# A change to a kernel

A Trainium2 kernel in raw Bass. Each change is traced through the code before it is run; then its result is given, and at the end why.

## The inputs

From the reference program:

~~~python
kernel_name = 'mk_vit_tower_d1_tok_img768_r4_b8002a'
~~~

The reference program's inputs, by name, type and shape:

~~~text
x: float32 [32, 3, 96, 96]
L0_tok_ln1_g: float32 [768]
L0_tok_ln1_b: float32 [768]
L0_tok_W: float32 [768, 192]
L0_tok_b: float32 [192]
L0_tok_ln2_g: float32 [192]
L0_tok_ln2_b: float32 [192]
L0_tok_cls_token: float32 [192]
L0_tok_pos_embed: float32 [1, 37, 192]
L0_attn_W_lin: float32 [576, 192]
L0_attn_b_lin: float32 [576]
L0_attn_conv_w: float32 [576, 1, 3]
L0_attn_conv_b: float32 [576]
L0_attn_W_out: float32 [192, 192]
L0_attn_b_out: float32 [192]
L0_attn_h_param: float32 [2, 192, 512]
L0_attn_win_b: float32 [1, 192, 1]
L0_attn_alphas: float32 [1, 192, 1]
L0_attn_Bmat: float32 [2, 1, 192, 1]
L0_ffn_input_ids: int32 [1, 512]
L0_ffn_gate_w: float32 [192, 8]
L0_ffn_gate_bias: float32 [8]
L0_ffn_w1: float32 [8, 192, 768]
L0_ffn_w2: float32 [8, 768, 192]
L0_ffn_w3: float32 [8, 192, 768]
L0_ffn_w1s: float32 [192, 768]
L0_ffn_w2s: float32 [768, 192]
L0_ffn_w3s: float32 [192, 768]
~~~

## The kernel

This version passes the check below. Parts that the changes do not touch are left out, as marked.

~~~python
from contextlib import ExitStack
import concourse.bass as bass
from concourse import mybir
ALU = mybir.AluOpType
ACT = mybir.ActivationFunctionType
F32 = mybir.dt.float32
F16 = mybir.dt.float16
I32 = mybir.dt.int32
AX = mybir.AxisListType
P = 128
B = 32
HB = 2
BH = B // HB
L = 37
LT = P // BH
TH = -(-L // LT)
LP = TH * LT
TILES = HB * TH
COLS = LP * BH
REAL = L * BH
PD = 768
FC = PD // P
D = 192
DT = D - P
ORDER = 2
PE_LAGS = (5, 11)
CB = REAL // 2
E = 8
I = 768
IC = I // P
EPS = 1e-5
# ... lines 32 to 35 left out
NX = E + 1
HI = I // 2
ROUTED = (TOPK * B * L + E * (P - 1)) // P
NT = TILES + ROUTED
GROUP = 8
GROUPS = (ROUTED - 2) // GROUP
assert TILES % 2 == 0 and ROUTED == GROUP * GROUPS + 2
ROW = 4 * P
XW = ROW // 2 + 1
SLOT = 6 * I + 2 * IC * D
W2_AT = 6 * I
# ... lines 47 to 53 stand in the diff
T_FULL, T_TILE = T_DOWN + TILES * E, T_DOWN + TILES * E + TILES
# ... lines 55 to 61 stand in the diff
            return ctx.enter_context(nc.sbuf_tensor(name, shape, dt))
        def sem(name):
            return ctx.enter_context(nc.semaphore(name))
        ps = ctx.enter_context(nc.psum_tensor("ps", [P, 8, 512], F32))
        ps_tok = ps[:, 0:6, :].rearrange("p (a b) (h n) -> p a (b h) n", a=HB, h=2)
        ps_flat = ps[:, :, :].rearrange("p b n -> p (b n)")
        def psum16(bank, n):
            return ps[:, bank, 0:n // 2].bitcast(F16)
        def cut(tensor, dt=F32):
            at = [0]
            def take(*shape, dtype=F32):
                n = 1
                for k in shape:
                    n *= k
                words = n // 2 if dtype == F16 else n
                view = tensor[:, at[0]:at[0] + words]
                at[0] += words
                assert at[0] <= tensor.shape[1], (at[0], tensor.shape)
                if dtype == F16:
                    view = view.bitcast(F16)
                if len(shape) == 1:
                    return view
                names = "abcd"[:len(shape)]
                return view.rearrange(f"p ({' '.join(names)}) -> p {' '.join(names)}", **dict(zip(names, shape)))
            return take
        id_sb = sb("id_sb", [P, P])
        id16 = sb("id16", [P, P], F16)
        ones = sb("ones", [P, P])
        y_at = sb("y_at", [P, 4, 1], I32)
        g1_sb = sb("g1_sb", [P, FC])
        b1_sb = sb("b1_sb", [P, FC])
        rows_sb = sb("rows_sb", [P, 4, D])
        cls_sb = sb("cls_sb", [BH, D])
        chan = [sb("chan_m_sb", [P, NCH]), sb("chan_t_sb", [P, NCH])]
        hp = [sb("hp_m_sb", [P, ORDER, L]), sb("hp_t_sb", [P, ORDER, L])]
        habs = [sb("habs_m", [P, ORDER, L]), sb("habs_t", [P, ORDER, L])]
        win = [sb("win_m", [P, L]), sb("win_t", [P, L])]
        hrec = sb("hrec", [P, ORDER, L])
        h0 = [sb("h0_m", [P, ORDER]), sb("h0_t", [P, ORDER])]
        step_sb = sb("step_sb", [P, L])
        gate = [sb("gate_m_sb", [P, E]), sb("gate_t_sb", [P, E])]
        gateb_sb = sb("gateb_sb", [P, E])
        stat = sb("stat", [P, TILES, 2, 6])
# ... lines 105 to 111 stand in the diff
        sums = sb("sums", [P, ORDER, TILES])
        gs = sb("gs", [P, 14, TILES * E])
        gr = sb("gr", [P, 4, TILES])
        tab = sb("tab", [P, NTAB])
        upper_sb = sb("upper_sb", [P, P])
        run = sb("run", [P, TILES + 1, E])
        tiles_of = sb("tiles_of", [P, E])
        first_tile = sb("first_tile", [P, E + 1])
        counts = sb("counts", [P, 2, TILES * E])
        scratch = sb("scratch", [P, ROUTED * E])
# ... lines 122 to 129 left out
        LATE = 3
        take = cut(slots[:, (NX - LATE) * SLOT // 2:])
        u = [take(HB, COLS), take(1, COLS)]
        v = [take(HB, COLS), take(1, COLS)]
        z = [take(HB, COLS), take(1, COLS)]
        x = [[take(HB, COLS), take(1, COLS)] for _ in range(ORDER)]
        y = z
        x_at = (NX - LATE) * SLOT // 2 + 9 * COLS
        x_tok = [slots[:, x_at + 3 * COLS * i:x_at + 3 * COLS * (i + 1)].rearrange("p (t n) -> p t n", t=TILES) for i in range(ORDER)]
        u_flat = u_tok[:, :, :].rearrange("p t n -> p (t n)")
        soft = [[u_flat[:, 0:HB * COLS].rearrange("p (h n) -> p h n", h=HB),
# ... lines 141 to 147 stand in the diff
        gathered = slots[:, 0:TILES * TOPK * D].rearrange("p (t k n) -> p t k n", t=TILES, k=TOPK)
        front = sb("front", [P, 8832])
        take = cut(front)
        w_sb = take(FC, D)
# ... lines 152 to 158 stand in the diff
        diag = [take(2, PE_LAGS[0], P)]
        diag.append(cut(front)(2, PE_LAGS[1], P))
        take = cut(front)
        xr_words = take(TILES, XW)
        xs_words = take(2, XW)
        rows16 = front[:, 0:(TILES + 2) * XW].bitcast(F16).rearrange("p (t n) -> p t n", n=2 * XW)
        xr = rows16[:, 0:TILES, :]
        xs = rows16[:, TILES:, :]
        xT = take(2, 4, P, dtype=F16)
        sg = take(2, HI)
        uc = take(2, HI)
        hid = take(2, HI)
        hhl = take(2, 2, HI, dtype=F16)
        hT = take(2, 2, 2 * HI, dtype=F16)
        ybuf = take(2, D)
# ... lines 174 to 180 stand in the diff
            hi_split lo_split x_turned x_copied up_done silu_done clip_done h_ready hi_done lo_done h_turned ha_copied
# ... lines 182 to 188 stand in the diff
         hi_split, lo_split, x_turned, x_copied, up_done, silu_done, clip_done, h_ready, hi_done, lo_done, h_turned, ha_copied,
         hb_copied, down_done, y_copied, summed, id16_set, diag_ready, v_base, conv_ready, s_turned, h0_ready) = S.values()
        s_x = [sem(f"s_x{j}") for j in range(KEPT)]
        s_w = [sem(f"s_w{r}") for r in range(RING)]
        s_xs = [sem(f"s_xs{j}") for j in range(2)]
        s_y = [sem(f"s_y{j}") for j in range(2)]
        s_gather = [sem(f"s_gather{t}") for t in range(TILES)]
        block = ctx.enter_context(nc.Block())
        small = [(w_sb, w_in), (id_sb[:, :], ident), (g1_sb[:, :], g1), (b1_sb[:, :], b1), (rows_sb[:, :, :], rows),
                 (chan[0][:, :], chan_m), (chan[1][:, :], chan_t), (hp[0][:, :, :], hp_m), (hp[1][:, :, :], hp_t),
                 (step_sb[:, :], steps)]
        later = [(pos_sb, pos), (cls_sb[:, :], cls), (wlin[0], wlin_m), (wlin[1], wlin_t),
# ... lines 201 to 206 left out
        def half(hb):
            return slice(64 * hb, 64 * hb + 64)
# ... lines 209 to 215 left out
        def at_least(eng, s, value):
            if not isinstance(value, int) or value > 0:
                eng.wait_ge(s, value)
        def load_chunk(eng, c):
# ... lines 220 to 222 left out
                eng.wait_ge(lo_split, c - RING + 1)
            src = (w1, w3)[q] if q < 2 else w2
            if q < 2:
                eng.dma_start(stage[:, r, 0:I], src[e, 0:P, :]).then_inc(s_w[r], 16)
                for hb in range(HB):
                    eng.dma_start(stage[half(hb), r, I:2 * I], src[e, P:D, :]).then_inc(s_w[r], 16)
            else:
                eng.dma_start(stage[:, r, 0:IC * D].rearrange("p (c n) -> p c n", c=IC),
                             src[e].rearrange("(c p) n -> p c n", p=P)).then_inc(s_w[r], 16)
        @block.sync
# ... lines 233 to 253 stand in the diff
                    sp.wait_ge(blank_set, 2)
                    sp.dma_start(x_rows.rearrange("(s p) n -> p s n", p=P), blank).then_inc(rows_cleared, 16)
            sp.wait_ge(s_scatter, 16 * TILES * TOPK)
            def load_x(s, par):
                sp.dma_start(xs_words[:, par, :], x_rows[bass.ts(s - TILES, P), :]).then_inc(s_xs[par], 16)
            def tiles(s0, n):
                for i in range(n):
                    sp.wait_ge(at_copied, s0 + i - TILES + 1)
                    load_x(s0 + i + 2, i % 2)
# ... lines 263 to 265 left out
            with sp.Fori(1, GROUPS) as q:
                tiles(q * GROUP + TILES, GROUP)
            for par in range(2):
                sp.wait_ge(s_y[par], 8 * ROUTED)
            for t in range(TILES):
                n = min(LT, L - (t % TH) * LT) * BH
                sp.dma_start(gathered[0:n, t, :, :],
                             y_rows[0:TOPK * TILES * P, :].rearrange("(k t p) n -> p t k n", k=TOPK, t=TILES)[0:n, t, :, :]).then_inc(s_gather[t], 16)
            for hb in range(HB):
                for j in range(TH):
                    n = min(LT, L - j * LT)
                    sp.wait_ge(summed, hb * TH + j + 1)
                    sp.dma_start(out[hb * BH:(hb + 1) * BH, j * LT:j * LT + n, :].rearrange("b l e -> l b e"),
                                 h_tok[0:n * BH, hb * TH + j, :]).then_inc(s_out, 16)
            sp.wait_ge(s_out, 16 * TILES)
        @block.gpsimd
        def _(pool):
            chain = [0]
            def link(ins):
                chain[0] += 1
                ins.then_inc(pool_c, 1)
                pool.wait_ge(pool_c, chain[0])
            pool.memset(ones[:, :], 1.0).then_inc(ones_set, 1)
            pool.memset(blank, 0.0).then_inc(blank_set, 1)
            pool.wait_ge(s_front, NFRONT)
            pool.tensor_copy(id16[:, :], id_sb[:, :]).then_inc(id16_set, 1)
# ... lines 292 to 295 left out
            link(pool.tensor_tensor(cls_sb[:, :], cls_sb[:, :], pos_sb[0:BH, 0, :], ALU.add))
            pool.tensor_tensor(pos_sb[:, :, :], pos_sb[:, :, :],
                               rows_sb[:, 2:3, :].to_broadcast([P, TH, D]), ALU.add).then_inc(pos_ready, 1)
            pool.wait_ge(pos_ready, 1)
            pool.tensor_tensor(wout[0][:, 0:P], wout[0][:, 0:P], id_sb[:, :], ALU.add).then_inc(wout_ready, 1)
            pool.wait_ge(wout_ready, 1)
            pool.tensor_tensor(wout[1][0:64, P:D], wout[1][0:64, P:D], id_sb[0:64, 0:64], ALU.add).then_inc(wout_ready, 1)
            pool.wait_ge(wout_ready, 2)
            pool.tensor_tensor(wout[1][64:P, P:D], wout[1][64:P, P:D], id_sb[64:P, 64:P], ALU.add).then_inc(wout_ready, 1)
# ... lines 305 to 322 left out
            pool.wait_ge(xlo_ready, 2 * HB)
# ... lines 324 to 329 left out
            link(pool.tensor_scalar(xr_words[:, :, XW - 1], xr_words[:, :, XW - 1], float(TILES * P), None, ALU.add))
# ... lines 331 to 352 left out
        def _(act):
            chain = [0]
            def link(ins):
                chain[0] += 1
                ins.then_inc(act_c, 1)
                act.wait_ge(act_c, chain[0])
# ... lines 359 to 362 left out
            def split_high(n):
                for c in range(done[0], done[0] + n):
                    e, q = divmod(c, CHUNKS)
                    r = c % RING
                    loaded(act, c)
                    if c == BLANK_IN * CHUNKS:
                        act.wait_ge(rows_cleared, 16)
                    w = weights(e, q)
                    if q < 2:
                        act.activation(w[:, 0:3:2, :], stage[:, r, :].rearrange("p (a n) -> p a n", a=2), ACT.Copy).then_inc(hi_split, 1)
                    else:
                        act.activation(w[:, 0, :], stage[:, r, 0:IC * D], ACT.Copy).then_inc(hi_split, 1)
                done[0] += n
# ... lines 376 to 396 stand in the diff
            def copy_uT(n, m, t):
                for hb in range(HB):
                    act.wait_ge(uT_ready, 2 * n + hb + 1)
                    act.activation(m[:, hb, :], ps_flat[:, hb * 2048:hb * 2048 + COLS], ACT.Copy).then_inc(u_ready, 1)
                    act.activation(t[half(hb), 0, :], ps_flat[half(hb), hb * 2048 + 1024:hb * 2048 + 1024 + COLS], ACT.Copy).then_inc(u_ready, 1)
            copy_uT(0, u[0], u[1])
            k = 0
            for n, (part, dst) in enumerate(((0, x[0]), (1, x[1]), (2, v))):
                if n:
                    split_high(1)
                    act.wait_ge(taps_done, 2 * n)
                for m in range(2):
                    for hb in range(HB if m == 0 else 1):
                        for s in range(2):
                            act.wait_ge(zps_ready, k + 1)
                            act.activation(z[m][:, hb, s * SPLIT:(s + 1) * SPLIT], ps[:, 5 + k % 3, 0:SPLIT], ACT.Identity,
                                           bias=chan[m][:, C_BLIN + part:C_BLIN + part + 1]).then_inc(z_copied, 1)
                            k += 1
                act.wait_ge(z_copied, k)
# ... lines 416 to 418 left out
            def exps(i):
                act.wait_ge(nmx_ready, i + 1)
                for t in range(TILES):
                    act.activation(x_tok[i][:, t, :], ps_tok[:, t // TH, t % TH, 0:D], ACT.Exp, bias=mx[:, i, t:t + 1],
                                   accum_out=sums[:, i, t:t + 1]).then_inc(exp_done, 1)
            def scale_rows(i):
                act.wait_ge(rec_ready, i + 1)
                for t in range(TILES):
                    act.activation(x_tok[i][:, t, :], x_tok[i][:, t, :], ACT.Copy, scale=sums[:, i, t:t + 1]).then_inc(soft_ready, 1)
            def copy_back(i):
                for r in range(4):
                    act.wait_ge(s_turned, 4 * i + r + 1)
                    to = soft[i][0][:, r, :] if r < 2 else soft[i][1][half(r - 2), 0, :]
                    src = ps_flat[:, 3072:3072 + COLS] if r < 2 else ps_flat[half(r - 2), 3072:3072 + COLS]
                    act.activation(to, src, ACT.Copy).then_inc(s_copied, 1)
# ... lines 434 to 443 left out
            sqrt(3)
            for hb in range(HB):
                ts = slice(hb * TH, (hb + 1) * TH)
                act.wait_ge(utok_ready, TILES + (hb + 1) * TH)
                act.activation(xr[:, ts, 0:P], u_tok[:, ts, 0:P], ACT.Copy).then_inc(xhi_ready, 1)
                for r in range(2):
                    ins = act.activation(xr[:, ts, P + r * DT:P + (r + 1) * DT], u_tok[:, ts, P:D], ACT.Copy)
                    if r:
                        ins.then_inc(xhi_ready, 1)
            copy_uT(1, u[0], u[1])
            def silu(s, hh):
                k = 2 * s + hh
                act.wait_ge(up_done, k + 1)
                at_least(act, h_ready, k - 1)
                act.activation(sg[:, hh, :], ps[:, hh, 0:HI], ACT.Silu).then_inc(silu_done, 1)
            def high(s, hh):
                k = 2 * s + hh
                act.wait_ge(h_ready, k + 1)
                at_least(act, h_turned, k - 1)
                act.activation(hhl[:, hh, 0, :], hid[:, hh, :], ACT.Copy).then_inc(hi_done, 1)
            def copy_x(s, par):
                act.wait_ge(x_turned, s + 1)
                at_least(act, up_done, 2 * s - 2)
                act.activation(xT[:, par, :, :].rearrange("p a n -> p (a n)"), psum16(6, ROW), ACT.Copy).then_inc(x_copied, 1)
            def copy_hb(s, par):
                act.wait_ge(h_turned, 2 * s + 2)
                at_least(act, down_done, s - 1)
                act.activation(hT[:, par, 1, :], psum16(5, 2 * HI), ACT.Copy).then_inc(hb_copied, 1)
            def tiles(s0, n, last=False):
                for i in range(n):
# ... lines 474 to 478 left out
                    if not (last and i == n - 1):
# ... lines 480 to 499 left out
                    split_high(1)
            with act.Fori(0, GROUPS) as q:
                tiles(q * GROUP + TILES, GROUP)
            tiles(NT - 2, 2, last=True)
            copy_hb(NT - 1, 1)
        @block.vector
        def _(dve):
            chain = [0]
            def link(ins):
# ... lines 509 to 531 stand in the diff
                link(dve.reciprocal(rstd[:, t0:t0 + TH], std[:, t0:t0 + TH]))
            dve.wait_ge(s_small, NSMALL)
            dve.wait_ge(ones_set, 1)
            for c in range(FC):
                dve.tensor_scalar(wg_sb[:, c, :], w_sb[:, c, :], g1_sb[:, c:c + 1], None, ALU.mult).then_inc(wg_ready, 1)
                dve.tensor_scalar(b1_wide[:, c, :], ones[:, :], b1_sb[:, c:c + 1], None, ALU.mult).then_inc(wg_ready, 1)
            dve.wait_ge(win_exp, 2)
            for k in range(2):
# ... lines 540 to 569 stand in the diff
                norm_scale(hb, 1)
                for t in range(t0, t0 + TH):
                    link(dve.tensor_scalar(h_tok[:, t, :], u_tok[:, t, :], mv[:, t, 0:1], rstd[:, t:t + 1], ALU.subtract, ALU.mult))
                link(dve.tensor_tensor(h_tok[:, ts, :], h_tok[:, ts, :], rows_sb[:, 1:2, :].to_broadcast([P, TH, D]), ALU.mult))
# ... lines 574 to 580 stand in the diff
                norm_scale(hb, 2)
                for t in range(t0, t0 + TH):
                    dve.tensor_scalar(u_tok[:, t, :], h_tok[:, t, :], mv[:, t, 0:1], rstd[:, t:t + 1], ALU.subtract, ALU.mult).then_inc(utok_ready, 1)
                dve.wait_ge(utok_ready, t0 + TH)
                link(dve.tensor_tensor(h_tok[:, ts, :], h_tok[:, ts, :], rows_sb[:, 3:4, :].to_broadcast([P, TH, D]), ALU.add))
            def row_max(i):
                dve.wait_ge(xT_ready, i + 1)
                link(dve.tensor_reduce(mx[:, i, :].rearrange("p (h t) -> p h t", h=HB), ps_tok[:, :, 0:TH, 0:D], AX.X, ALU.max))
                dve.tensor_scalar(mx[:, i, :], mx[:, i, :], -1.0, None, ALU.mult).then_inc(nmx_ready, 1)
            def row_scale(i):
                dve.wait_ge(exp_done, TILES * (i + 1))
                dve.reciprocal(sums[:, i, :], sums[:, i, :]).then_inc(rec_ready, 1)
            for n, (part, dst) in enumerate(((0, x[0]), (1, x[1]), (2, v))):
                dve.wait_ge(tap2_ready, 2 * n + 2)
                for m in range(2):
                    for back in (1, 2):
                        o = back * BH
                        tap = chan[m][:, C_TAP + 3 * part + 2 - back:C_TAP + 3 * part + 3 - back]
                        ins = dve.scalar_tensor_tensor(out=dst[m][:, :, o:], in0=z[m][:, :, 0:COLS - o], scalar=tap,
                                                       in1=dst[m][:, :, o:], op0=ALU.mult, op1=ALU.add)
                        if back == 1:
                            link(ins)
                        else:
                            ins.then_inc(taps_done, 1)
# ... lines 605 to 607 left out
                if part == 2:
                    for m in range(2):
                        dve.tensor_tensor(v[m][:, :, :], v[m][:, :, :], u[m][:, :, :], ALU.add).then_inc(v_base, 1)
# ... lines 611 to 613 left out
            for i in range(ORDER):
# ... lines 615 to 617 left out
                for j in range(first, L):
# ... lines 619 to 621 left out
                    for m in range(2):
                        if j == first:
                            link(dve.tensor_scalar(y[m][:, :, o:REAL], v[m][:, :, 0:REAL - o], hp[m][:, i, j:j + 1], None, ALU.mult))
                        else:
                            link(dve.scalar_tensor_tensor(out=y[m][:, :, o:REAL], in0=v[m][:, :, 0:REAL - o], scalar=hp[m][:, i, j:j + 1],
                                                          in1=y[m][:, :, o:REAL], op0=ALU.mult, op1=ALU.add))
                dve.wait_ge(conv_ready, i + 1)
                dve.wait_ge(s_copied, 4 * (i + 1))
                for m in range(2):
                    n = HB if m == 0 else 1
                    both = y[m][:, :, 0:REAL].rearrange("p h (b c) -> p h b c", b=2)
                    link(dve.tensor_tensor(both, both, ps[:, 4 * m:4 * m + 2 * n, 0:CB].rearrange("p (h b) c -> p h b c", h=n), ALU.add))
                    link(dve.tensor_tensor(y[m][:, :, 0:REAL], y[m][:, :, 0:REAL], soft[i][m][:, :, 0:REAL], ALU.mult))
                    dve.tensor_tensor(v[m][:, :, 0:REAL], v[m][:, :, 0:REAL], y[m][:, :, 0:REAL], ALU.add).then_inc(v_ready, 1)
                dve.wait_ge(v_ready, 2 * (i + 1))
            for hb in range(HB):
                t0 = hb * TH
# ... lines 639 to 645 stand in the diff
                for t in range(t0, t0 + TH):
                    dve.tensor_scalar(u_tok[:, t, :], h_tok[:, t, :], mv[:, t, 0:1], rstd[:, t:t + 1], ALU.subtract, ALU.mult).then_inc(utok_ready, 1)
            for hb in range(HB):
                ts = slice(hb * TH, (hb + 1) * TH)
                dve.wait_ge(xhi_ready, 2 * (hb + 1))
                dve.tensor_tensor(xr[:, ts, 2 * P:3 * P], u_tok[:, ts, 0:P], xr[:, ts, 0:P], ALU.subtract).then_inc(xlo_ready, 1)
                for r in range(2):
                    ins = dve.tensor_tensor(xr[:, ts, 3 * P + r * DT:3 * P + (r + 1) * DT], u_tok[:, ts, P:D],
                                            xr[:, ts, P:P + DT], ALU.subtract)
                    if r:
                        ins.then_inc(xlo_ready, 1)
            dve.wait_ge(gate_ps, 1)
            G = gs
            link(dve.tensor_copy(G[:, 6, :].rearrange("p (h n) -> p h n", h=HB), ps[:, 4:6, 0:TH * E]))
            link(dve.tensor_scalar(G[:, 7, :], G[:, 6, :], -1.0, None, ALU.mult))
            dve.tensor_tensor(G[:, 0, :], G[:, 6, :], G[:, 7, :], ALU.max).then_inc(g1s, 1)
            dve.wait_ge(gexp, 1)
            dve.tensor_scalar(G[:, 2, :], G[:, 1, :], 1.0, None, ALU.add).then_inc(g2s, 1)
# ... lines 664 to 666 left out
            link(dve.tensor_tensor(G[:, 8, :], G[:, 8, :], G[:, 9, :], ALU.add))
            link(dve.reciprocal(G[:, 8, :], G[:, 8, :]))
            link(dve.tensor_tensor(G[:, 8, :], G[:, 8, :], G[:, 1, :], ALU.mult))
            dve.wait_ge(gln, 1)
            link(dve.tensor_tensor(G[:, 3, :], G[:, 3, :], G[:, 9, :], ALU.max))
            link(dve.tensor_tensor(G[:, 3, :], G[:, 3, :], G[:, 8, :], ALU.mult))
            dve.scalar_tensor_tensor(out=G[:, 4, :], in0=G[:, 6, :], scalar=0.0, in1=G[:, 3, :], op0=ALU.max, op1=ALU.add).then_inc(g3s, 1)
            def v3(k):
                return G[:, k, :].rearrange("p (t e) -> p t e", e=E)
            def over(k):
                return gr[:, k, :].rearrange("p (t a) -> p t a", a=1).to_broadcast([P, TILES, E])
            def largest(k):
                if k == 0:
                    dve.wait_ge(gsq, 1)
                    link(dve.tensor_tensor(v3(6), v3(5), gateb_sb[:, :].rearrange("p (a e) -> p a e", a=1).to_broadcast([P, TILES, E]), ALU.add))
                link(dve.tensor_reduce(gr[:, k, :], v3(6), AX.X, ALU.max))
                link(dve.tensor_tensor(v3(7), v3(6), over(k), ALU.is_equal))
                link(dve.tensor_tensor(G[:, 7, :], G[:, 7, :], tab[:, T_DOWN:T_DOWN + TILES * E], ALU.mult))
                link(dve.tensor_reduce(gr[:, 2, :], v3(7), AX.X, ALU.max))
                link(dve.tensor_tensor(v3(10 + k), v3(7), over(2), ALU.is_equal))
                if k == 0:
                    link(dve.scalar_tensor_tensor(out=G[:, 6, :], in0=G[:, 10, :], scalar=-1e30, in1=G[:, 6, :], op0=ALU.mult, op1=ALU.add))
            def chosen():
                real = tab[:, T_REAL:T_REAL + TILES].rearrange("p (t a) -> p t a", a=1).to_broadcast([P, TILES, E])
                for k in range(TOPK):
                    link(dve.tensor_tensor(v3(10 + k), v3(10 + k), real, ALU.mult))
                dve.tensor_tensor(G[:, 12, :], G[:, 10, :], G[:, 11, :], ALU.add).then_inc(m_ready, 1)
            def copy_counts():
                dve.wait_ge(pre_ready, 1)
                dve.tensor_copy(counts[:, :, :], ps[:, 7, 0:2 * TILES * E].rearrange("p (k n) -> p k n", k=2)).then_inc(pre_copied, 1)
# ... lines 697 to 734 left out
            def clip(s, hh):
                dve.wait_ge(up_done, 2 * s + hh + 1)
                dve.tensor_scalar(uc[:, hh, :], ps[:, 2 + hh, 0:HI], LIMIT, -LIMIT, ALU.min, ALU.max).then_inc(clip_done, 1)
            def hidden(s, hh):
# ... lines 739 to 742 left out
                dve.scalar_tensor_tensor(out=hid[:, hh, :], in0=sg[:, hh, :], scalar=SILU_LIMIT, in1=uc[:, hh, :],
                                         op0=ALU.min, op1=ALU.mult).then_inc(h_ready, 1)
# ... lines 745 to 748 left out
            def copy_ha(s, par):
                dve.wait_ge(h_turned, 2 * s + 1)
                at_least(dve, down_done, s - 1)
                dve.tensor_copy(hT[:, par, 0, :], psum16(4, 2 * HI)).then_inc(ha_copied, 1)
            def add_y(s):
                dve.wait_ge(down_done, s + 1)
                dve.tensor_tensor(h_tok[:, s, :], h_tok[:, s, :], ps[:, 7, 0:D], ALU.add).then_inc(y_copied, 1)
            def copy_y(s, par, n_stored):
                dve.wait_ge(down_done, s + 1)
                at_least(dve, s_y[par], n_stored)
                dve.tensor_copy(ybuf[:, par, :], ps[:, 7, 0:D]).then_inc(y_copied, 1)
# ... lines 760 to 789 left out
            for t in range(TILES):
                n = min(LT, L - (t % TH) * LT) * BH
                dve.wait_ge(s_gather[t], 16)
                for k in range(TOPK):
                    ins = dve.scalar_tensor_tensor(out=h_tok[0:n, t, :], in0=gathered[0:n, t, k, :], scalar=wk[0:n, k, t:t + 1],
                                                   in1=h_tok[0:n, t, :], op0=ALU.mult, op1=ALU.add)
                    if k == TOPK - 1:
                        ins.then_inc(summed, 1)
                    else:
                        link(ins)
        @block.tensor
        def _(pe):
            def mm(o, lhsT, rhs, first, last):
                return pe.matmul(o, lhsT, rhs, start=first, stop=last, skip_group_check=True)
            pe.wait_ge(s_small, NSMALL)
# ... lines 805 to 822 stand in the diff
                    return pe.transpose(ps_flat[0:DT, o:o + P], src[:, t, P:D], id_sb[:, :])
                return pe.transpose(ps_flat[:, o:o + P], src[:, t, D - P:D], id_sb[:, :])
            def transpose_u(n):
                for hb in range(HB):
                    for j in range(TH):
                        t = hb * TH + j
                        pe.wait_ge(utok_ready, n * TILES + t + 1)
                        o = hb * 2048 + j * P
                        pe.transpose(ps_flat[:, o:o + P], u_tok[:, t, 0:P], id_sb[:, :])
                        last = transpose_tail(hb, o + 1024, t)
                    last.then_inc(uT_ready, 1)
            pe.wait_ge(s_front, NFRONT)
            pe.wait_ge(emb_read, TILES)
            transpose_u(0)
            pe.wait_ge(u_ready, 4)
            k = 0
            def project(part):
                nonlocal k
                c0 = part * D
                for m in range(2):
                    for hb in range(HB if m == 0 else 1):
                        for s in range(2):
                            if k >= 3:
                                pe.wait_ge(z_copied, k - 2)
                            cs = slice(s * SPLIT, (s + 1) * SPLIT)
                            if m == 0:
                                o = ps[:, 5 + k % 3, 0:SPLIT]
                                mm(o, wlin[0][:, c0:c0 + P], u[0][:, hb, cs], True, False)
                                last = mm(o, wlin[1][half(hb), c0:c0 + P], u[1][half(hb), 0, cs], False, True)
                            else:
                                for h in range(HB):
                                    o = ps[half(h), 5 + k % 3, 0:SPLIT]
                                    mm(o, wlin[0][:, c0 + P:c0 + D], u[0][:, h, cs], True, False)
                                    last = mm(o, wlin[1][half(h), c0 + P:c0 + D], u[1][half(h), 0, cs], False, True)
                            last.then_inc(zps_ready, 1)
                            k += 1
            def to_tokens(i):
                for t in range(TILES):
                    hb, j = divmod(t, TH)
                    cs = slice(j * P, (j + 1) * P)
                    pe.transpose(ps_tok[:, hb, j, 0:P], x[i][0][:, hb, cs], id_sb[:, :])
                    last = pe.transpose(ps_tok[:, hb, j, P:D], x[i][1][half(hb), 0, cs], id_sb[half(hb), half(hb)])
                last.then_inc(xT_ready, 1)
            def to_channels(i):
                pe.wait_ge(soft_ready, (i + 1) * TILES)
                for r in range(4):
                    at_least(pe, s_copied, 4 * i + r)
                    for j in range(TH):
                        t = (r % 2) * TH + j
                        o = 3072 + j * P
                        if r < 2:
                            last = pe.transpose(ps_flat[:, o:o + P], x_tok[i][:, t, 0:P], id_sb[:, :])
                        else:
                            last = transpose_tail(r - 2, o, t, x_tok[i])
                    last.then_inc(s_turned, 1)
            def long_conv(i):
                pe.wait_ge(diag_ready, 2 * sum(PE_LAGS[0:i + 1]))
                for a in range(3):
                    m, hb = divmod(a, HB)
                    for j in range(PE_LAGS[i]):
                        for b in range(2):
                            lo, hi = max(j * BH, b * CB), (b + 1) * CB
                            last = mm(ps[:, 2 * a + b, lo - b * CB:CB], diag[i][:, m, j, :], v[m][:, hb, lo - j * BH:hi - j * BH],
                                      j == 0, j == PE_LAGS[i] - 1)
                last.then_inc(conv_ready, 1)
# ... lines 888 to 891 left out
            pe.wait_ge(z_copied, k)
# ... lines 893 to 905 left out
            for t in range(TILES):
# ... lines 907 to 909 left out
                mm(ps_tok[:, t // TH, t % TH, 0:D], v[1][half(hb), 0, cs], wout[1][half(hb), :], False, True).then_inc(o_ready, 1)
            pe.wait_ge(var_ready, 8)
            transpose_u(1)
            pe.wait_ge(u_ready, 8)
            for t in range(TILES):
# ... lines 915 to 917 left out
                last = mm(ps[:, 4 + hb, j * E:(j + 1) * E], u[1][half(hb), 0, cs], gate[1][half(hb), :], False, True)
            last.then_inc(gate_ps, 1)
            def count():
# ... lines 921 to 923 left out
                mm(ps[:, 7, n8:2 * n8], ones[:, :], gs[:, 12, :], True, True).then_inc(pre_ready, 1)
            def turn_x(s, rows):
                at_least(pe, x_copied, s)
                for a in range(4):
                    last = pe.transpose(psum16(6, ROW)[:, a * P:(a + 1) * P], rows[:, a * P:(a + 1) * P], id16[:, :])
                last.then_inc(x_turned, 1)
            def up(s, par, hh, place):
                pe.wait_ge(x_copied, s + 1)
                at_least(pe, h_ready, 2 * s + hh - 1)
                for n in range(2):
                    for i, (a, b) in enumerate(((0, 0), (0, 1), (2, 0), (1, 2), (3, 2))):
                        at = place + (n * 3 * I + b * I + hh * HI)
                        last = mm(ps[:, 2 * n + hh, 0:HI], xT[:, par, a, :], w16[:, bass.ds(at, HI)], i == 0, i == 4)
                last.then_inc(up_done, 1)
            def turn_h(s, hh):
# ... lines 939 to 941 left out
                for a in range(2 * IC // 2):
                    last = pe.transpose(psum16(4 + hh, 2 * HI)[:, a * P:(a + 1) * P],
                                        hhl[:, hh, :, :].rearrange("p a n -> p (a n)")[:, a * P:(a + 1) * P], id16[:, :])
                last.then_inc(h_turned, 1)
            def down(s, par, place):
# ... lines 947 to 949 left out
                for c in range(IC):
                    hh, i = divmod(c, IC // 2)
                    for a, b in ((0, 0), (0, 1), (1, 0)):
                        at = place + (W2_AT + b * IC * D + c * D)
                        last = mm(ps[:, 7, 0:D], hT[:, par, hh, a * HI + i * P:a * HI + (i + 1) * P], w16[:, bass.ds(at, D)],
                                  c == 0 and a == b == 0, c == IC - 1 and a == 1)
                last.then_inc(down_done, 1)
# ... lines 957 to 985 left out
            def tiles(s0, n, loads, first=False, last=False):
                here = place_of(s0)
                before = 0 if first else place_of(s0 - 1)
                for i in range(n):
# ... lines 990 to 993 left out
                    if not (last and i == n - 1):
# ... lines 995 to 1003 left out
            tiles(NT - 2, 2, ROUTED // 2, last=True)
            turn_h(NT - 1, 1)
            down(NT - 1, 1, place_of(NT - 1))
def kernel(**inputs):
# ... lines 1008 to 1012 left out
    def tiles(m):
        n = m.shape[2]
        padded = np.zeros((HB, LP, BH, n), f32)
        padded[:, :m.shape[1]] = m.reshape(HB, BH, m.shape[1], n).transpose(0, 2, 1, 3)
        return padded.reshape(TILES, P, n)
# ... lines 1018 to 1020 left out
        return np.ascontiguousarray(m[:P]), np.concatenate([m[P:], m[P:]])
    patches = a["x"].reshape(B, 3, 6, 16, 6, 16).transpose(0, 2, 4, 3, 5, 1).reshape(B, 36, PD)
    patches = np.concatenate([np.zeros((B, 1, PD), f32), patches], axis=1)
    xtok = tiles(patches)
    pos = np.zeros((LP, D), f32)
    pos[:L] = a["L0_tok_pos_embed"][0]
    chan = np.concatenate([a["L0_attn_b_lin"].reshape(3, D).T,
                           a["L0_attn_conv_w"].reshape(3, D, 3).transpose(1, 0, 2).reshape(D, 9),
                           a["L0_attn_conv_b"].reshape(3, D).T, a["L0_attn_alphas"].reshape(D, 1),
# ... lines 1030 to 1036 stand in the diff
        "w_in": a["L0_tok_W"].reshape(FC, P, D).transpose(1, 0, 2),
        "g1": a["L0_tok_ln1_g"].reshape(FC, P).T,
        "b1": a["L0_tok_ln1_b"].reshape(FC, P).T,
        "rows": wide(np.stack([a["L0_tok_b"], a["L0_tok_ln2_g"], a["L0_tok_ln2_b"], a["L0_attn_b_out"]])),
        "cls": np.broadcast_to(a["L0_tok_cls_token"], (BH, D)),
    }
    ins["wlin_m"], ins["wlin_t"] = split(a["L0_attn_W_lin"].T)
    ins["chan_m"], ins["chan_t"] = split(chan)
    ins["hp_m"], ins["hp_t"] = split(a["L0_attn_h_param"].transpose(1, 0, 2)[:, :, :L])
    ins["wout_m"], ins["wout_t"] = split(a["L0_attn_W_out"].T)
    ins["gate_m"], ins["gate_t"] = split(a["L0_ffn_gate_w"])
    ins["gate_b"] = wide(a["L0_ffn_gate_bias"])
    table = np.zeros((P, NTAB), f32)
    where = np.arange(P)[:, None] // BH + LT * (np.arange(TILES)[None, :] % TH)
    table[:, T_REAL:T_REAL + TILES] = where < L
# ... lines 1052 to 1055 left out
    ins["tables"] = table
    ins["upper"] = np.triu(np.ones((P, P), f32), 1)
    for n in ("w1", "w3", "w2"):
        ins[n] = np.concatenate([a["L0_ffn_" + n + "s"][None], a["L0_ffn_" + n]])
    nc = bacc.Bacc("TRN2", target_bir_lowering=False, num_devices=1)
    arrays, args = {}, []
    for name, m in ins.items():
        arrays["in_" + name] = np.ascontiguousarray(m)
        args.append(nc.dram_tensor("in_" + name, m.shape, F32, kind="ExternalInput").ap())
    args.append(nc.dram_tensor("out_0", (B, L, D), F32, kind="ExternalOutput").ap())
    build(nc, *args)
    r = run_bass_kernel_spmd(nc, [arrays], core_ids=[0])
    return r.results[0]["out_0"]
~~~

## The check

Each version is built for the chip and then run in the instruction-level simulator with its race detector on. The run must end, and the outputs must be finite and agree with the reference within bounds. A version can fail by a data race, a semaphore race, a deadlock, NaN or inf, wrong values, a read of memory that it has not written, or a refusal by the build. The simulator fills memory that was never written with NaN and refuses most reads of bytes that still belong to an earlier tile.

## Change 1, to the kernel above

~~~diff
--- before.py
+++ after.py
@@ -47,7 +47,8 @@
 CHUNKS = 3
 CHUNK = 2 * I
 RING = 3
-KEPT = 5
+KEPT = 7
+TURNED = 4
 C_BLIN, C_TAP, C_CONVB, C_ALPHA, C_WINB, C_BMAT = 0, 3, 12, 15, 16, 17
 NCH = C_BMAT + ORDER
 T_REAL, T_DOWN = 0, TILES
@@ -55,7 +56,7 @@
 T_ID = T_TILE + ROUTED
 T_PAD = T_ID + TILES
 NTAB = T_PAD + ROUTED
-def build(nc, xtok, xfeat, pos, ident, steps, w_in, g1, b1, rows, cls, wlin_m, wlin_t, chan_m, chan_t,
+def build(nc, xtok, pos, ident, steps, w_in, g1, b1, rows, cls, wlin_m, wlin_t, chan_m, chan_t,
           hp_m, hp_t, wout_m, wout_t, gate_m, gate_t, gate_b, tables, upper, w1, w3, w2, out):
     with ExitStack() as ctx:
         def sb(name, shape, dt=F32):
@@ -105,7 +106,6 @@
         mv = sb("mv", [P, TILES, 2])
         std = sb("std", [P, TILES])
         rstd = sb("rstd", [P, TILES])
-        nmr = sb("nmr", [P, TILES])
         h_tok = sb("h_tok", [P, TILES, D])
         u_tok = sb("u_tok", [P, TILES, D])
         mx = sb("mx", [P, ORDER, TILES])
@@ -141,7 +141,7 @@
                  u_flat[:, HB * COLS:].rearrange("p (h n) -> p h n", h=1)], x[0]]
         take = cut(slots[:, (NX - LATE) * SLOT // 2 + 3 * COLS:])
         xt = take(KEPT, PD)
-        xf = take(KEPT, FC, P)
+        xf = take(TURNED, FC, P)
         BLANK_IN = NX - LATE - 2
         blank = slots[:, BLANK_IN * SLOT // 2:BLANK_IN * SLOT // 2 + ROUTED * XW].rearrange("p (s n) -> p s n", s=ROUTED)
         assert ROUTED * XW <= SLOT
@@ -152,7 +152,6 @@
         wg_sb = take(FC, D)
         b1_wide = take(FC, P)
         pos_sb = take(TH, D)
-        colsum = take(D)
         shift = take(D)
         wlin = [take(3 * D), take(3 * D)]
         wout = [take(D), take(D)]
@@ -174,7 +173,7 @@
         x_rows = nc.dram_tensor("x_rows", [ROUTED * P, XW], F32).ap()
         y_rows = nc.dram_tensor("y_rows", [(TOPK * TILES + ROUTED) * P, D], F32).ap()
         names = """s_small s_front s_out ones_set dve_c act_c pool_c wg_ready win_exp hw_ready habs_ready hsum_ready
-            cols_ready emb_ready emb_read var_ready std_ready utok_ready uT_ready u_ready zps_ready z_copied
+            xf_turned xf_copied shift_ps shift_set wc_ready cols_ready emb_ready emb_read var_ready std_ready utok_ready uT_ready u_ready zps_ready z_copied
             tap2_ready taps_done xT_ready exp_done rec_ready soft_ready sT_ready s_copied v_ready
             wout_ready o_ready gate_ps gexp gln gsq g1s g2s g3s pos_ready nmx_ready
             blank_set at_copied rows_cleared stats_done xhi_ready xlo_ready m_ready pre_ready pre_copied slots_ready place_ready s_scatter
@@ -182,7 +181,7 @@
             hb_copied down_done y_copied summed id16_set diag_ready v_base conv_ready s_turned h0_ready""".split()
         S = {n: sem(n) for n in names}
         (s_small, s_front, s_out, ones_set, dve_c, act_c, pool_c, wg_ready, win_exp, hw_ready, habs_ready, hsum_ready,
-         cols_ready, emb_ready, emb_read, var_ready, std_ready, utok_ready, uT_ready, u_ready, zps_ready, z_copied,
+         xf_turned, xf_copied, shift_ps, shift_set, wc_ready, cols_ready, emb_ready, emb_read, var_ready, std_ready, utok_ready, uT_ready, u_ready, zps_ready, z_copied,
          tap2_ready, taps_done, xT_ready, exp_done, rec_ready, soft_ready, sT_ready, s_copied, v_ready,
          wout_ready, o_ready, gate_ps, gexp, gln, gsq, g1s, g2s, g3s, pos_ready, nmx_ready,
          blank_set, at_copied, rows_cleared, stats_done, xhi_ready, xlo_ready, m_ready, pre_ready, pre_copied, slots_ready, place_ready, s_scatter,
@@ -233,21 +232,15 @@
         def _(sp):
             for dst, src in small:
                 sp.dma_start(dst, src).then_inc(s_small, 16)
-            def patches(t):
-                k = t % KEPT
+            for t in range(TILES):
                 if t >= KEPT:
                     sp.wait_ge(stats_done, t - KEPT + 1)
-                    sp.wait_ge(emb_ready, t - KEPT + 1)
-                sp.dma_start(xt[:, k, :], xtok[t]).then_inc(s_x[k], 16)
-                sp.dma_start(xf[:, k, :, :], xfeat[t]).then_inc(s_x[k], 16)
-            for t in range(KEPT):
-                patches(t)
+                    sp.wait_ge(xf_turned, 2 * (t - KEPT + 1))
+                sp.dma_start(xt[:, t % KEPT, :], xtok[t]).then_inc(s_x[t % KEPT], 16)
             for dst, src in later:
                 sp.dma_start(dst, src).then_inc(s_front, 16)
             for c in range(RING):
                 load_chunk(sp, c)
-            for t in range(KEPT, TILES):
-                patches(t)
             for c in range(RING, NX * CHUNKS):
                 load_chunk(sp, c)
                 if c == RING:
@@ -376,21 +369,29 @@
             act.wait_ge(hw_ready, 2)
             for k in range(2):
                 act.activation(habs[k][:, :, :], hp[k][:, :, :], ACT.Abs).then_inc(habs_ready, 1)
-            def sqrt(n):
-                for hb in range(HB):
+            def sqrt(n, halves=range(HB)):
+                for hb in halves:
                     act.wait_ge(var_ready, 2 * n + hb + 1)
                     act.activation(std[:, hb * TH:(hb + 1) * TH], std[:, hb * TH:(hb + 1) * TH], ACT.Sqrt).then_inc(std_ready, 1)
+            for t in range(TILES):
+                for h in range(2):
+                    act.wait_ge(xf_turned, 2 * t + h + 1)
+                    at_least(act, emb_ready, t - TURNED + 1)
+                    act.activation(xf[:, t % TURNED, h * FC // 2:(h + 1) * FC // 2, :].rearrange("p c n -> p (c n)"),
+                                   ps[:, 6 + h, 0:PD // 2], ACT.Copy).then_inc(xf_copied, 1)
+                if t == TH + 1:
+                    sqrt(0, range(1))
             def diagonals(i):
                 act.wait_ge(h0_ready, 2)
                 for m in range(2):
                     for j in range(PE_LAGS[i]):
                         tap = hp[m][:, i, j:j + 1] if j else h0[m][:, i:i + 1]
                         act.activation(diag[i][:, m, j, :], id_sb[:, :], ACT.Copy, scale=tap).then_inc(diag_ready, 1)
-            sqrt(0)
+            sqrt(0, range(1, HB))
             diagonals(0)
             sqrt(1)
             act.wait_ge(emb_ready, TILES)
-            act.wait_ge(cols_ready, 1)
+            act.wait_ge(shift_ps, 1)
             diagonals(1)
             sqrt(2)
             split_high(1)
@@ -509,23 +510,20 @@
                 chain[0] += 1
                 ins.then_inc(dve_c, 1)
                 dve.wait_ge(dve_c, chain[0])
-            vr = [0]
-            def norm_stats(src, hb, width, n):
-                t0 = hb * TH
-                for t in range(t0, t0 + TH):
-                    if n == 0:
-                        dve.wait_ge(s_x[t % KEPT], 32 * (t // KEPT + 1))
-                    for k in range(width // 384 if width > 384 else 1):
-                        w = min(width, 384)
-                        link(dve.bn_stats(stat[:, t, k, :], src[:, t % KEPT if n == 0 else t, k * w:(k + 1) * w]))
-                    nk = 2 if width > 384 else 1
-                    ins = dve.bn_aggr(mv[:, t, :], stat[:, t, 0:nk, :])
-                    if n == 0:
-                        ins.then_inc(stats_done, 1)
-                        dve.wait_ge(stats_done, t + 1)
-                    else:
-                        link(ins)
-                dve.tensor_scalar(std[:, t0:t0 + TH], mv[:, t0:t0 + TH, 1], EPS, None, ALU.add).then_inc(var_ready, 1)
+            def patch_stats(t):
+                dve.wait_ge(s_x[t % KEPT], 16 * (t // KEPT + 1))
+                for k in range(2):
+                    link(dve.bn_stats(stat[:, t, k, :], xt[:, t % KEPT, k * PD // 2:(k + 1) * PD // 2]))
+                dve.bn_aggr(mv[:, t, :], stat[:, t, :, :]).then_inc(stats_done, 1)
+                dve.wait_ge(stats_done, t + 1)
+            def variances(hb):
+                ts = slice(hb * TH, (hb + 1) * TH)
+                dve.tensor_scalar(std[:, ts], mv[:, ts, 1], EPS, None, ALU.add).then_inc(var_ready, 1)
+            def norm_stats(src, hb):
+                for t in range(hb * TH, (hb + 1) * TH):
+                    link(dve.bn_stats(stat[:, t, 0, :], src[:, t, :]))
+                    link(dve.bn_aggr(mv[:, t, :], stat[:, t, 0:1, :]))
+                variances(hb)
             def norm_scale(hb, n):
                 t0 = hb * TH
                 dve.wait_ge(std_ready, 2 * n + hb + 1)
@@ -540,30 +538,33 @@
                 link(dve.tensor_scalar(win[k][:, :], win[k][:, :], chan[k][:, C_WINB:C_WINB + 1], None, ALU.add))
                 dve.tensor_tensor(hp[k][:, :, :], hp[k][:, :, :], win[k][:, :].rearrange("p (a n) -> p a n", a=1).to_broadcast([P, ORDER, L]),
                                   ALU.mult).then_inc(hw_ready, 1)
-            norm_stats(xt, 0, PD, 0)
+            patch_stats(0)
+            dve.wait_ge(cols_ready, 1)
+            dve.scalar_tensor_tensor(out=wg_sb, in0=ps[:, 5, 0:D].rearrange("p (a n) -> p a n", a=1).to_broadcast([P, FC, D]),
+                                     scalar=-1.0 / PD, in1=wg_sb, op0=ALU.mult, op1=ALU.add).then_inc(wc_ready, 1)
+            for t in range(1, TH):
+                patch_stats(t)
+            variances(0)
             dve.wait_ge(hsum_ready, 1)
-            link(dve.reciprocal(hrec[:, :, :], ps[:, 7, 0:ORDER * L].rearrange("p (o l) -> p o l", o=ORDER)))
+            link(dve.reciprocal(hrec[:, :, :], ps[:, 4, 256:256 + ORDER * L].rearrange("p (o l) -> p o l", o=ORDER)))
+            dve.tensor_tensor(shift[:, :], ps[:, 4, 0:D], rows_sb[:, 0, :], ALU.add).then_inc(shift_set, 1)
+            dve.wait_ge(shift_set, 1)
             for k in range(2):
                 link(dve.tensor_tensor(hp[k][:, :, :], hp[k][:, :, :], hrec[:, :, :], ALU.mult))
                 dve.tensor_tensor(h0[k][:, :], hp[k][:, :, 0], chan[k][:, C_BMAT:C_BMAT + ORDER], ALU.add).then_inc(h0_ready, 1)
-            dve.wait_ge(cols_ready, 1)
-            link(dve.tensor_copy(colsum[:, :], ps[:, 6, 0:D]))
-            link(dve.tensor_tensor(shift[:, :], ps[:, 6, 256:256 + D], rows_sb[:, 0, :], ALU.add))
-            norm_stats(xt, 1, PD, 0)
+            for t in range(TH, TILES):
+                patch_stats(t)
+            variances(1)
             for hb in range(HB):
                 t0 = hb * TH
                 ts = slice(t0, t0 + TH)
                 norm_scale(hb, 0)
-                link(dve.scalar_tensor_tensor(out=nmr[:, ts], in0=mv[:, ts, 0], scalar=-1.0, in1=rstd[:, ts], op0=ALU.mult, op1=ALU.mult))
-                dve.wait_ge(emb_ready, t0 + TH)
                 for t in range(t0, t0 + TH):
-                    dve.tensor_scalar(u_tok[:, t, :], ps_tok[:, t // TH, t % TH, 0:D], rstd[:, t:t + 1], None, ALU.mult).then_inc(emb_read, 1)
+                    dve.wait_ge(emb_ready, t0 + min((t - t0) // 2 * 2 + 2, TH))
+                    dve.scalar_tensor_tensor(out=u_tok[:, t, :], in0=ps_tok[:, t // TH, t % TH, 0:D], scalar=rstd[:, t:t + 1],
+                                             in1=shift[:, :], op0=ALU.mult, op1=ALU.add).then_inc(emb_read, 1)
                 dve.wait_ge(emb_read, t0 + TH)
-                for t in range(t0, t0 + TH):
-                    link(dve.scalar_tensor_tensor(out=u_tok[:, t, :], in0=colsum[:, :], scalar=nmr[:, t:t + 1], in1=u_tok[:, t, :], op0=ALU.mult, op1=ALU.add))
-                sh = shift[:, :].rearrange("p (a n) -> p a n", a=1).to_broadcast([P, TH, D])
-                link(dve.tensor_tensor(u_tok[:, ts, :], u_tok[:, ts, :], sh, ALU.add))
-                norm_stats(u_tok, hb, D, 1)
+                norm_stats(u_tok, hb)
             for hb in range(HB):
                 t0 = hb * TH
                 ts = slice(t0, t0 + TH)
@@ -574,7 +575,7 @@
                 dve.wait_ge(pos_ready, 1)
                 link(dve.tensor_tensor(h_tok[:, ts, :], h_tok[:, ts, :], pos_sb[:, :, :], ALU.add))
                 link(dve.tensor_copy(h_tok[0:BH, t0, :], cls_sb[:, :]))
-                norm_stats(h_tok, hb, D, 2)
+                norm_stats(h_tok, hb)
             for hb in range(HB):
                 t0 = hb * TH
                 ts = slice(t0, t0 + TH)
@@ -639,7 +640,7 @@
                 ts = slice(t0, t0 + TH)
                 dve.wait_ge(o_ready, (hb + 1) * TH)
                 link(dve.tensor_tensor(h_tok[:, ts, :], h_tok[:, ts, :], ps_tok[:, hb, 0:TH, 0:D], ALU.add))
-                norm_stats(h_tok, hb, D, 3)
+                norm_stats(h_tok, hb)
             for hb in range(HB):
                 t0 = hb * TH
                 norm_scale(hb, 3)
@@ -805,18 +806,35 @@
             pe.wait_ge(ones_set, 1)
             pe.wait_ge(wg_ready, 2 * FC)
             for c in range(FC):
-                mm(ps[:, 6, 0:D], ones[:, :], wg_sb[:, c, :], c == 0, c == FC - 1)
+                last = mm(ps[:, 5, 0:D], ones[:, :], wg_sb[:, c, :], c == 0, c == FC - 1)
+            last.then_inc(cols_ready, 1)
             for c in range(FC):
-                last = mm(ps[:, 6, 256:256 + D], b1_wide[:, c, :], w_sb[:, c, :], c == 0, c == FC - 1)
-            last.then_inc(cols_ready, 1)
+                last = mm(ps[:, 4, 0:D], b1_wide[:, c, :], w_sb[:, c, :], c == 0, c == FC - 1)
+            last.then_inc(shift_ps, 1)
             pe.wait_ge(habs_ready, 2)
-            mm(ps[:, 7, 0:ORDER * L], ones[:, :], habs[0][:, :, :].rearrange("p o l -> p (o l)"), True, False)
-            mm(ps[:, 7, 0:ORDER * L], ones[0:64, :], habs[1][0:64, :, :].rearrange("p o l -> p (o l)"), False, True).then_inc(hsum_ready, 1)
-            for t in range(TILES):
-                pe.wait_ge(s_x[t % KEPT], 32 * (t // KEPT + 1))
+            mm(ps[:, 4, 256:256 + ORDER * L], ones[:, :], habs[0][:, :, :].rearrange("p o l -> p (o l)"), True, False)
+            mm(ps[:, 4, 256:256 + ORDER * L], ones[0:64, :], habs[1][0:64, :, :].rearrange("p o l -> p (o l)"), False, True).then_inc(hsum_ready, 1)
+            def turn_patches(t):
+                pe.wait_ge(s_x[t % KEPT], 16 * (t // KEPT + 1))
+                for h in range(2):
+                    at_least(pe, xf_copied, 2 * t + h - 1)
+                    for i in range(FC // 2):
+                        c = h * FC // 2 + i
+                        last = pe.transpose(ps[:, 6 + h, i * P:(i + 1) * P], xt[:, t % KEPT, c * P:(c + 1) * P], id_sb[:, :])
+                    last.then_inc(xf_turned, 1)
+            def embed(t):
+                pe.wait_ge(xf_copied, 2 * t + 2)
                 for c in range(FC):
-                    last = mm(ps_tok[:, t // TH, t % TH, 0:D], xf[:, t % KEPT, c, :], wg_sb[:, c, :], c == 0, c == FC - 1)
+                    last = mm(ps_tok[:, t // TH, t % TH, 0:D], xf[:, t % TURNED, c, :], wg_sb[:, c, :], c == 0, c == FC - 1)
                 last.then_inc(emb_ready, 1)
+            turn_patches(0)
+            pe.wait_ge(wc_ready, 1)
+            for t in range(1, TILES):
+                turn_patches(t)
+                if t - 1 == TH:
+                    pe.wait_ge(shift_set, 1)
+                embed(t - 1)
+            embed(TILES - 1)
             pe.wait_ge(emb_ready, TILES)
             def transpose_tail(hb, o, t, src=u_tok):
                 if hb == 0:
@@ -1030,7 +1048,6 @@
                            a["L0_attn_win_b"].reshape(D, 1), a["L0_attn_Bmat"].reshape(ORDER, D).T], axis=1)
     ins = {
         "xtok": xtok,
-        "xfeat": xtok.reshape(TILES, P, FC, P).transpose(0, 3, 2, 1),
         "pos": pos.reshape(TH, LT, 1, D).repeat(BH, 2).reshape(TH, P, D).transpose(1, 0, 2),
         "ident": np.eye(P, dtype=f32),
         "steps": wide(np.linspace(0.0, 1.0, 512, dtype=f32)[:L]),
~~~

### Trace

1. The diff, hunk by hunk:
   - KEPT goes 5→7, TURNED=4 is new, and `xfeat` leaves `build` and `ins`.
   - `nmr` and `colsum` go. `xf` becomes `take(TURNED, FC, P)`.
   - Five semaphores are added: xf_turned, xf_copied, shift_ps, shift_set, wc_ready. s_x has 7 members.
   - SP loads all ten xt tiles first, then `later`, then chunks.
   - ACT copies transposed patches from banks 6 and 7 into xf, with the first Sqrt half inside the loop. `diagonals(1)` waits on shift_ps.
   - DVE splits the statistics, centres `wg_sb` in place from bank 5, reads bank 4 for hrec and shift, and forms u_tok in one operation.
   - PE puts column sums in bank 5 and shift plus hsum in bank 4. It transposes patches into banks 6 and 7, then embeds.

2. Constants: BH=16, TH=5, TILES=10, COLS=640, FC=6, D=192. SLOT = 4608+2304 = 6912 halves, 3456 words. `ps_tok` puts tiles 0,1 in bank 0; 2,3 in bank 1; 4 in bank 2; 5,6 in bank 3; 7,8 in bank 4; 9 in bank 5.

3. Does the larger ring fit? Three late slots hold 10368 words, less 3*COLS=1920 leaves 8448. xt takes 7*768=5376 and xf 4*768=3072, together 8448. That is exact if `slots` is NX slots wide; its declaration is left out, but the NX indexing matches. The new tail (words 9600 to 10368 of the late area) lies beyond x and x_tok and belongs to the last expert's weights, split much later. `blank` covers slots 4 and 5 and ends where the late area begins.

4. Who overwrites xt and xf later? `copy_uT(0...)` writes only words 0 to 1920, which is u. z, x and v are written after zps_ready. PE reaches that after all embeds and after utok_ready from DVE, which follows all patch statistics. Both readers are finished.

5. The front layout: w_sb 0–1152, wg_sb to 2304, b1_wide to 3072, pos to 4032, shift to 4224, wlin to 5376, wout to 5760, diag[0] to 7040. No DMA destination overlaps shift. diag[1] covers 0–2816, over w_sb, wg_sb and part of b1_wide. ACT waits emb_ready 10, the last wg_sb reads, and shift_ps, the last b1_wide and w_sb reads. The centring write precedes embed through wc_ready. The expert buffers moved relative to wlin and wout, but they are written after o_ready has led to the gate stage.

6. SP refill. t=7 waits stats_done 1 and xf_turned 2: slot 0 was read by DVE and both halves turned by PE. t=8 waits 2 and 4; t=9 waits 3 and 6. s_x[0] reaches 32 only after both consumers passed 16, so a wait cannot be met by the wrong load. Waits of 16*(t//7+1) match one DMA per tile.

7. Could SP stall `later` for ever? The stats for tiles 0..2 need s_small, ones_set, win_exp and cols_ready. The visible inputs (steps, chan, hp, g1, b1, w) are all in `small`. Pool sets ones_set before its s_front wait; PE waits s_front only after the embeds. The ACT lines producing win_exp are left out; the printed ones need nothing from `later`.

8. PE/ACT handshake on banks 6 and 7. t=0: waits are -1 and 0, skipped. t=1: bank 6 needs xf_copied 1, bank 7 needs 2. t=9: 17 and 18. Bank 6+h is copy number 2t+h+1, so its previous copy is count 2t+h-1, which matches. ACT in bank 6 and PE in bank 7 are separate banks; the Trainium skill's PSUM page makes the bank and quadrant the collision unit.

9. xf slots. ACT t=4 needs emb_ready 1, t=9 needs 6; slot t%4 was last read by embed(t-4), whose count is t-3. embed(t) waits xf_copied 2t+2. For t=9 this is 20, the full count.

10. Deadlock in the interleaving? PE runs turn(t), then embed(t-1). turn(5) needs copy count 10, where ACT's tile 4 needs emb_ready 1, already issued. At t=6 ACT has made 14 copies, then waits var_ready 1. DVE supplies it after statistics of tiles 0..4 and cols_ready, with no need of later ACT work. PE before embed(5) waits shift_set, which needs hsum_ready, posted before turn(0). hsum needs habs_ready, which ACT posts before the copy loop. The chain has no cycle.

11. Bank 5: DVE reads after cols_ready while PE writes bank 4. Embed tile 9 writes bank 5 after wc_ready. Bank 4: hsum starts a second group beside the finished shift group. By the Trainium skill's PSUM page a first matmul clears bits, not data, so shift survives. DVE waits hsum_ready for both reads, and shift_set follows the linked reciprocal; embeds 7 and 8 in bank 4 come after that wait.

12. In-place wg_sb: DVE waits cols_ready, after PE waited wg_ready 12 and read all six chunks. The operation has one PSUM and one SBUF input and an immediate scalar, legal for VectorE. wc_ready comes before the first embed.

13. Values. wg − colsum/768 contracted with x gives x·wg − mean·colsum. Times rstd plus shift equals the old expression. The transpose of xt[:, c*P] gives [feature, token] in xf chunk c, the layout of xfeat. The halves h*FC//2 are 0:3 and 3:6, 384 words in one bank. Normalised weights use rstd only, so dropping nmr loses nothing.

14. Reads of ps_tok beside embeds. DVE waits emb_ready 2,2,4,4,5 in the first half and 7,7,9,9,10 in the second. Each value means every tile in that bank is done, so PE has left it. emb_read totals 10 before transpose_u(0). That also reaches banks 6 and 7, whose last ACT reads were waited by embed(9).

15. Norm counters. var_ready is 1,2 for patches, then 3..8 in three calls, matching 2n+hb+1 and PE's wait 8. variances(hb) reads mv after stats_done or links. std half 0 is rewritten only after norm_scale(0,0) waited std_ready 1. Splitting sqrt(0) keeps std_ready order 1,2.

16. Names and order: the five semaphores follow hsum_ready in both the string and the tuple; `ins` and the arguments both drop xfeat. Visible semaphore names stay under the 256 on the core, of which some are reserved.

17. The forecast is a pass. The riskiest new access is the PE write of transposes into banks 6 and 7 beside ACT copies, closed by `at_least(pe, xf_copied, 2 * t + h - 1)`. The exact 8448-word fit is the next risk, resting on the unprinted width of `slots`.

Verdict before the run: it passes the check (chance of passing: 91 in 100).

### Result

The version passed the check.

## Why change 1 passed

A near version failed with a data race:

~~~text
PsumBankConflict: PSUM bank conflict (core 0): DVE READ(ps) and the earlier PE WRITE(ps) both use PSUM bank 4, partitions 0-31, and nothing orders them: the earlier instruction is PE instruction #128 and engine DVE is only synchronized with PE instructions through #122.
Prior Instruction I-3282 :  PE Matmult out=[dt.float32@ps_set+2304:[[4096, 128], [1, 192]]] in=[dt.float32@front_set+2112:[[8832, 128], [1, 192]], dt.float32@slots_set+28672:[[31104, 128], [1, 128]]] start_tensor_calc=False stop_tensor_calc=True tile_size=(128, 128) tile_position=(0, 0)  update:S[emb_ready]++1
[cut]
~~~

From that version to this one:

~~~diff
--- before.py
+++ after.py
@@ -561,5 +561,5 @@
                 norm_scale(hb, 0)
                 for t in range(t0, t0 + TH):
-                    dve.wait_ge(emb_ready, t + 1)
+                    dve.wait_ge(emb_ready, t0 + min((t - t0) // 2 * 2 + 2, TH))
                     dve.scalar_tensor_tensor(out=u_tok[:, t, :], in0=ps_tok[:, t // TH, t % TH, 0:D], scalar=rstd[:, t:t + 1],
                                              in1=shift[:, :], op0=ALU.mult, op1=ALU.add).then_inc(emb_read, 1)
~~~

The easiest place to break is DVE reading embeddings while PE still embeds. In `ps_tok` tiles 7 and 8 share bank 4; the pairs 0,1, 2,3 and 5,6 share banks too, and tiles 4 and 9 stand alone. The old code waited `emb_ready` `t0 + TH` before a half's reads. The new one reads tile by tile, with `dve.wait_ge(emb_ready, t0 + min((t - t0) // 2 * 2 + 2, TH))`: 2,2,4,4,5, then 7,7,9,9,10. PE has therefore finished the whole bank before each read.

The near version waited `t + 1`. Its message names PE #128 writing `ps_set+2304`, which is 4*512+256: tile 8's columns in bank 4. DVE was synchronized only through #122, six instructions earlier. In PE's order those six are all of tile 8's matmuls, so #122 is the last transpose of tile 9, which ACT's last copies waited for before the `std_ready` that DVE had waited on; tile 7's embedding ended at #116. So the read is likely tile 7's, released at 8. The message supplies the ordering failure; the deciding rule, that two engines conflict by bank and quadrant even at disjoint columns, is on the Trainium skill's PSUM page too. That page says the hardware does not arbitrate: such a collision raises an error and mostly returns wrong data to readers. A chip run is not run.

The transpose handshake on banks 6 and 7 also holds: bank 6+h waits `2 * t + h - 1` copies.

The trace in hindsight. The forecast was right, and step 14 decided it: it listed 2,2,4,4,5 and 7,7,9,9,10 and tied each to a finished bank. No step that the verdict rests on is false. Step 3 is wrong in one detail: `blank` has `ROUTED * XW` words, and since `XW` is 257 that cannot equal the 6912 words of slots 4 and 5, so it ends short of the late area, which is harmless. Step 17 ranked banks 6 and 7 as riskiest, while the near version broke in bank 4. Step 3 rested on the unprinted width of `slots`; the message's row of 31104 words is 9*3456, so 20736+1920+8448 = 31104 fits exactly. Step 7 rested partly on left-out lines for `win_exp`, and step 16 on an uncounted semaphore total; the simulator run ended without a deadlock or a build refusal.

To carry over. When a wait for a whole group of matmul outputs is split into waits per tile, map each tile to its PSUM bank and check that every wait covers all PE writes to the bank being read, not only the tile's own columns.
